# A change to a kernel

A Trainium2 kernel in raw Bass. Each change is traced through the code before it is run; then its result is given, and at the end why.

## The inputs

The reference program's inputs, by name, type and shape:

~~~text
L0_attn_x: float32 [4, 2048, 512]
L0_attn_wq: float32 [512, 512]
L0_attn_wk: float32 [512, 512]
L0_attn_wv: float32 [512, 512]
L0_attn_wo: float32 [512, 512]
L0_ffn_Wq: float32 [512, 512]
L0_ffn_bq: float32 [512]
L0_ffn_Wk: float32 [512, 512]
L0_ffn_bk: float32 [512]
L0_ffn_Wv: float32 [512, 512]
L0_ffn_bv: float32 [512]
L0_ffn_Wp: float32 [512, 512]
L0_ffn_bp: float32 [512]
L0_ffn_Wr: float32 [15, 512]
L0_ffn_br: float32 [15]
L0_ffn_Ws: float32 [2, 512]
L0_ffn_bs: float32 [2]
L0_ffn_temperature: float32 [16, 1, 1]
L0_ffn_query_embedding: float32 [16, 1, 32]
~~~

## The kernel

This version passes the check below. Parts that the changes do not touch are left out, as marked.

~~~python
from contextlib import ExitStack
import concourse.bass as bass
from concourse import mybir
F32 = mybir.dt.float32
F16 = mybir.dt.float16
BF16 = mybir.dt.bfloat16
I32 = mybir.dt.int32
ALU = mybir.AluOpType
ACT = mybir.ActivationFunctionType
AX = mybir.AxisListType
P = 128
B, S, D, H, HD = 4, 2048, 512, 16, 32
HG = P // HD
NG = H // HG
KC = D // P
NIG = B * NG
TT = S // P
NT = B * TT
BT = 4
BN = BT * P
NB = S // BN
QN = 512
NQ = S // QN
NBLK = NIG * NB
W6 = 6 * P
Q_, K_, V_, LQ_, LK_, LV_ = range(6)
NR, NS = 15, 2
NL = NR + NS
# ... lines 29 to 31 left out
NFIN = 5
# ... lines 33 to 44 left out
FIRST, LAST = -NB, NBLK
# ... lines 46 to 49 left out
def prepared(s):
    n = s + NB
    return n if 0 <= n < NBLK else None
def trailing(s):
    p = s + NB - 1
    return p if 0 <= p < NBLK else None
def ended(s):
    return s - 1 if attends(s - 1) else None
# ... lines 58 to 81 stand in the diff
    whi_d, wlo_d = scratch("whi_scratch", [NG, P, 6 * BN]), scratch("wlo_scratch", [NG, P, 6 * BN])
    xhi_d, xlo_d = scratch("xhi_scratch", [NT, P, KC * P]), scratch("xlo_scratch", [NT, P, KC * P])
    ohi_d, olo_d = scratch("ohi_scratch", [NT, P, NG, P]), scratch("olo_scratch", [NT, P, NG, P])
    hhi_d, hlo_d = scratch("hhi_scratch", [NT, P, NG, P]), scratch("hlo_scratch", [NT, P, NG, P])
    rden_d, rdl_d, rq_d = (nc.dram_tensor(name, [HG, BT * P], F32, kind="Internal").ap()
                           for name in ("rden_scratch", "rdl_scratch", "rq_scratch"))
    with ExitStack() as ctx:
# ... lines 89 to 99 left out
        def sb(name, shape, dt=F32):
            off = cursor[0]
            cursor[0] += size(shape, dt)
            return at(name, shape, dt, off)
# ... lines 104 to 109 left out
        bp, bg = sb("bp", [P, D]), sb("bg", [P, NL])
# ... lines 111 to 117 left out
        s_o, s_g, u_o, u_h, u_g = (sb(n, [P, 1]) for n in ("s_o", "s_g", "u_o", "u_h", "u_g"))
# ... lines 119 to 126 left out
        w_hi, w_lo = sb("w_hi", [P, 6, KC, P], F16), sb("w_lo", [P, 6, KC, P], F16)
        x_hi, x_lo = ([sb(f"{n}{i}", [P, BT, KC, P], F16) for i in range(2)] for n in ("x_hi", "x_lo"))
        fin = [sb(f"fin{i}", [P, 2, KC, P], F16) for i in range(NFIN)]
        y = [sb(f"y{i}", [P, D]) for i in range(2)]
# ... lines 131 to 137 stand in the diff
        mrow = sb("mrow", [P, S], F16)
        mone = sb("mone", [P, P], F16)
# ... lines 140 to 148 left out
        hm, rden, rden_c = sb("hm", [P, QN]), sb("rden", [P, QN]), sb("rden_c", [HG * BT, P])
        h_hi, h_lo = sb("h_hi", [P, QN], F16), sb("h_lo", [P, QN], F16)
        qb, sq = sb("qb", [P, BN]), sb("sq", [P, BN])
        rq_c, rq = sb("rq_c", [HG * BT, P]), sb("rq", [P, BN])
# ... lines 153 to 160 left out
        rdl_c, rdl, o1 = sb("rdl_c", [HG * BT, P]), sb("rdl", [P, BN]), sb("o1", [P, BN])
# ... lines 162 to 180 left out
        OUT = 4
        X1, X0, X2 = bank[5], bank[6], bank[7]
# ... lines 183 to 189 left out
        den_out, den_in, rden_out, rden_in, dl_out, dl_in, rdl_out, rdl_in, rq_out, rq_in = (
            sem(n) for n in ("den_out", "den_in", "rden_out", "rden_in", "dl_out", "dl_in", "rdl_out", "rdl_in", "rq_out", "rq_in"))
        settled, pool_const, dve_const, act_const, pool_pow = (
            sem(n) for n in ("settled", "pool_const", "dve_const", "act_const", "pool_pow"))
# ... lines 194 to 202 left out
        k_proj, khi_done, klo_done, ksq_done, kmax_mm, kmax_red = (
            sem(n) for n in ("k_proj", "khi_done", "klo_done", "ksq_done", "kmax_mm", "kmax_red"))
        q_proj, qb_done, ssq_mm, ss_kept, rn_done, rns_done, rq_mm, rq_kept, qs_done, qhi_done, qlo_done = (
            sem(n) for n in ("q_proj", "qb_done", "ssq_mm", "ss_kept", "rn_done", "rns_done", "rq_mm", "rq_kept", "qs_done",
                             "qhi_done", "qlo_done"))
        v_proj, v_kept = sem("v_proj"), sem("v_kept")
        kmx1_ready, bound_turned, bound_dve, flag_ready = (
            sem(n) for n in ("kmx1_ready", "bound_turned", "bound_dve", "flag_ready"))
        ql_proj, kl_proj, ql_part, kl_part, phq_done, phk_done, phk_turned, pk_kept = (
            sem(n) for n in ("ql_proj", "kl_proj", "ql_part", "kl_part", "phq_done", "phk_done", "phk_turned", "pk_kept"))
        scan_done, pz_ready, dl_mm, dl_kept, rdl_done = (sem(n) for n in ("scan_done", "pz_ready", "dl_mm", "dl_kept", "rdl_done"))
        at_done, am_ready, kv_done, kv_kept, state_ready, num_done, num_kept, o1_ready, ohi_done, olo_done = (
            sem(n) for n in ("at_done", "am_ready", "kv_done", "kv_kept", "state_ready", "num_done", "num_kept", "o1_ready", "ohi_done",
                             "olo_done"))
        scan_staged, scan_scored, scan_max, scan_turned, scan_row, scan_dve = (
            sem(n) for n in ("scan_staged", "scan_scored", "scan_max", "scan_turned", "scan_row", "scan_dve"))
        scored, exped, weighted, summed, out_kept, den_done, den_kept, rden_done, hm_done, hhi_done, hlo_done = (
            sem(n) for n in ("scored", "exped", "weighted", "summed", "out_kept", "den_done", "den_kept", "rden_done", "hm_done",
                             "hhi_done", "hlo_done"))
        fin_used, lg_kept, gate_z, gate_exp, gain_ready, f_dve, y_biased, yo_done, y_done = (
            sem(n) for n in ("fin_used", "lg_kept", "gate_z", "gate_exp", "gain_ready", "f_dve", "y_biased", "yo_done", "y_done"))
# ... lines 224 to 234 left out
        def _(sp):
# ... lines 236 to 253 left out
            def load_x(t):
                if t >= 2:
                    sp.wait_ge(x_turned, t - 1)
                sp.dma_start(x_in[t % 2][:], x_d[t // TT, token_rows(t), :]).then_inc(xt_loaded[t % 2], 16)
            def store_x(t):
                sp.wait_ge(xhi_kept, t + 1)
                sp.dma_start(xhi_d[t], xt_hi[t % 2][:].rearrange("p k n -> p (k n)")).then_inc(xt_stored[t % 2], 16)
                sp.wait_ge(xlo_kept, t + 1)
                sp.dma_start(xlo_d[t], xt_lo[t % 2][:].rearrange("p k n -> p (k n)")).then_inc(xt_stored[t % 2], 16)
            def load_block(n):
                first = (n // (NB * NG) * NB + n % NB) * BT
                for i in range(2):
                    sp.wait_ge(xt_stored[i], (first + BT) // 2 * 32)
                if n >= 2:
                    sp.wait_ge(ql_proj, n - 1)
                for tile, src in ((x_hi, xhi_d), (x_lo, xlo_d)):
                    sp.dma_start(tile[n % 2][:].rearrange("p t k n -> p t (k n)"),
                                 src[first:first + BT].rearrange("t p e -> p t e")).then_inc(xb_loaded[n % 2], 16)
            def load_weights(g, *mats):
                for a in mats:
                    sp.dma_start(w_hi[:, a].rearrange("p k n -> p (k n)"), whi_d[g, :, a * BN:(a + 1) * BN]).then_inc(w_loaded[a], 16)
                    sp.dma_start(w_lo[:, a].rearrange("p k n -> p (k n)"), wlo_d[g, :, a * BN:(a + 1) * BN]).then_inc(w_loaded[a], 16)
# ... lines 276 to 278 left out
            def store_o(n):
                sp.wait_ge(ohi_done, n + 1)
                sp.dma_start(ohi_d[block_tiles(n)].rearrange("t p n -> p t n"), o_hi[:].rearrange("p (t n) -> p t n", t=BT)
                             ).then_inc(o_stored, 16)
                sp.wait_ge(olo_done, n + 1)
                sp.dma_start(olo_d[block_tiles(n)].rearrange("t p n -> p t n"), o_lo[:].rearrange("p (t n) -> p t n", t=BT)
                             ).then_inc(o_stored, 16)
            def store_h_hi(m):
                sp.wait_ge(hhi_done, m + 1)
                sp.dma_start(hhi_d[block_tiles(m)].rearrange("t p n -> p t n"), h_hi[:].rearrange("p (t n) -> p t n", t=BT)
                             ).then_inc(h_stored, 16)
            def store_h_lo(m):
                sp.wait_ge(hlo_done, m + 1)
                sp.dma_start(hlo_d[block_tiles(m)].rearrange("t p n -> p t n"), h_lo[:].rearrange("p (t n) -> p t n", t=BT)
                             ).then_inc(h_stored, 16)
# ... lines 294 to 303 left out
            def load_y(t):
                if t >= 2:
                    sp.wait_ge(y_stored[t % 2], t // 2 * 16)
                sp.dma_start(y[t % 2][:], x_d[t // TT, token_rows(t), :]).then_inc(y_loaded[t % 2], 16)
            def store_y(t):
                sp.wait_ge(y_done, t + 1)
                sp.dma_start(out_d[t // TT, token_rows(t), :], y[t % 2][:]).then_inc(y_stored[t % 2], 16)
# ... lines 311 to 325 left out
            def pack(dst, scratch_d, src, out_sem, in_sem, i):
                sp.dma_start(scratch_d, src[::HD, :]).then_inc(out_sem, 16)
                sp.wait_ge(out_sem, (i + 1) * 16)
                sp.dma_start(dst[:], scratch_d.rearrange("h (t n) -> (h t) n", t=BT)).then_inc(in_sem, 16)
            def spread(dst, scratch_d, src, out_sem, in_sem, i, used):
                sp.dma_start(scratch_d.rearrange("h (t n) -> (h t) n", t=BT), src).then_inc(out_sem, 16)
# ... lines 332 to 405 stand in the diff
                sp.wait_ge(xt_stored[i], NT // 2 * 32)
            sp.wait_ge(o_stored, NBLK * 32)
            sp.wait_ge(h_stored, NBLK * 32)
        @block.gpsimd
        def _(pool):
# ... lines 411 to 437 left out
            def add_bias(t):
                pool.wait_ge(y_loaded[t % 2], (t // 2 + 1) * 16)
                g_.tensor_tensor(y[t % 2][:], y[t % 2][:], bp[:], ALU.add).then_inc(y_biased, 1)
            for t in range(TT):
# ... lines 442 to 456 stand in the diff
            s_ = nc.scalar
            act.wait_ge(temp_neg, 1)
            s_.activation(tnt[:], tnt[:], ACT.Exp).then_inc(act_const, 1)
            act.wait_ge(temp_one, 1)
            s_.activation(tnt[:], tnt[:], ACT.Ln).then_inc(act_const, 1)
            for g in range(NG):
                act.wait_ge(wraw_in[g], 16)
                act.wait_ge(n2_done, g)
                s_.activation(wsq[:], w_raw[g][:], ACT.Square).then_inc(wsq_ready, 1)
            act.wait_ge(wop_in, 16)
            act.wait_ge(const_in, N_CONST)
            for i in range(2):
                act.wait_ge(n2_done, NG + i)
                for k in range(2):
                    ins = s_.activation(wsq_flat[:, k * 2 * D:(k + 1) * 2 * D].rearrange("p (a n) -> p a n", a=2),
# ... lines 472 to 506 left out
            def split_q(n):
                g = n // NB % NG
                act.wait_ge(qs_done, n + 1)
                s_.activation(q_hi[n % NRING][:], qb[:], ACT.Identity, bias=c2[:, g:g + 1]).then_inc(qhi_done, 1)
# ... lines 511 to 554 left out
            def keep_out(m):
                act.wait_ge(weighted, (m + 1) * TT)
                act.wait_ge(hlo_done, m)
                s_.activation(hm[:], bank[OUT], ACT.Copy).then_inc(out_kept, 1)
            def keep_den(m):
                act.wait_ge(den_done, m + 1)
                act.wait_ge(hm_done, m)
                s_.activation(rden[:], X2, ACT.Copy).then_inc(den_kept, 1)
            def split_h(m):
                g = m // NB % NG
                act.wait_ge(hm_done, m + 1)
                act.wait_ge(h_stored, m * 32)
                s_.activation(h_hi[:], hm[:], ACT.Identity, bias=bvs[:, g:g + 1]).then_inc(hhi_done, 1)
# ... lines 568 to 582 left out
            def gate_exps(f):
                act.wait_ge(gate_z, f + 1)
                s_.activation(z[:], z[:], ACT.Exp).then_inc(gate_exp, 1)
            def step(s, wide):
                n, p, mp, t = prepared(s), trailing(s), ended(s), norm_tile(s)
                for kt in range(TT):
# ... lines 589 to 616 left out
                    if kt == 8 and n is not None:
                        phi_parts(X0, (kl_proj, n + 1), kl_part, (phq_done, n))
                    if kt == 9 and mp is not None:
                        split_h(mp)
                    if kt == 10 and n is not None:
# ... lines 622 to 644 stand in the diff
                            with act.Fori(0, BT) as j:
                                act.wait_ge(scan_scored, ig * SCANS + h * TT + q * BT + j + 1)
                                act.sem_inc(settled, 1)
                                for i, src in enumerate((q_hi[r], q_lo[r])):
                                    ins = s_.activation(scan_q[rows32(h), i, :], src[rows32(h), bass.ds(j * P, P)], ACT.Copy)
                                ins.then_inc(scan_staged, 1)
                    for s in range(ig * NQ, (ig + 1) * NQ):
                        step(s, True)
                with act.Else():
# ... lines 654 to 661 stand in the diff
            t_ = nc.tensor
            pe.wait_ge(pool_const, POOL_CONST)
            for g in range(NG):
                pe.wait_ge(wsq_ready, g + 1)
                for a in range(2):
                    for k in range(KC):
                        last = t_.matmul(bank[2 * g + a][:, 0:3 * P], ones[:], wsq[:, k, a * 3 * P:(a + 1) * 3 * P],
                                         start=(k == 0), stop=(k == KC - 1))
                last.then_inc(n2_done, 1)
            pe.wait_ge(n2_kept, NG)
            for i in range(2):
                pe.wait_ge(wsq_ready, NG + i + 1)
                for k in range(2):
                    for a in range(2):
                        last = t_.matmul(bank[4 + a], ones[:], wsq_flat[:, (2 * k + a) * D:(2 * k + a + 1) * D],
# ... lines 677 to 716 left out
            def total(m):
                pe.wait_ge(summed, (m + 1) * N_ADDS)
                for h in range(HG):
                    last = t_.matmul(X2[rows32(h), :], ones_v[:], acc[:, h, :], start=True, stop=True)
                last.then_inc(den_done, 1)
# ... lines 722 to 752 left out
            def numerators(p):
                for j in range(BT):
# ... lines 755 to 757 left out
                    for h in range(HG):
                        last = t_.matmul(X1[rows32(h), cols128(j)], vl[:, j, rows32(h)], am[:, h, j, :], start=False, stop=True,
                                         skip_group_check=True)
                last.then_inc(num_done, 1)
            def turn_r(n):
                pe.wait_ge(rns_done, n + 1)
                t_.transpose(X1[0:HG * BT, 0:P], rns[:].rearrange("p h t -> p (h t)"), ident[:]).then_inc(rq_mm, 1)
            def sum_k(n):
                pe.wait_ge(ksq_done, n + 1)
                t_.matmul(X1[0:HG, :], headmask_b[:], ksq[:], start=True, stop=True).then_inc(kmax_mm, 1)
            def turn_phk(n):
                pe.wait_ge(phk_done, n + 1)
# ... lines 770 to 783 stand in the diff
                    pe.wait_ge(fin_loaded[u % NFIN], (u // NFIN + 1) * 32)
                    for k in range(KC):
                        for i, w in ((0, wg_hi), (0, wg_lo), (1, wg_hi)):
                            last = t_.matmul(bk[:, j * NL:(j + 1) * NL], fin[u % NFIN][:, i, k, :], w[:, k, :],
                                             start=(k == 0 and i == 0 and w is wg_hi), stop=(k == KC - 1 and i == 1))
                    last.then_inc(fin_used, 1)
            def score(m, kt, wide):
# ... lines 791 to 794 left out
                for kk, qq in ((kh, qh), (kh, ql), (kl, qh)):
                    for h in range(HG):
                        last = t_.matmul(bank[h], kk[rows32(h), cols128(kt)], qq[rows32(h), :], start=(kk is kh and qq is qh),
# ... lines 798 to 803 left out
            def weigh(m, kt):
                i = m * TT + kt
                pe.wait_ge(exped, 2 * i + 2)
                if kt == 0:
                    pe.wait_ge(out_kept, m)
                for h in range(HG):
                    last = t_.matmul(bank[OUT][rows32(h), :], v[m // NB % 2][:, kt, rows32(h)], prob[i % 3][:, h, :],
                                     start=(kt == 0), stop=(kt == TT - 1))
                last.then_inc(weighted, 1)
            def step(s, wide):
                n, p, mp, t = prepared(s), trailing(s), ended(s), norm_tile(s)
                for kt in range(TT):
# ... lines 816 to 822 left out
                    if kt == 0 and n is not None:
                        pe.wait_ge(dl_kept, n)
                        query(n)
                    if kt == 1:
# ... lines 827 to 834 stand in the diff
                            pe.wait_ge(den_kept, mp + 1)
                        sum_q(n)
                        key(n)
                    if kt == 3 and p is not None:
                        pe.wait_ge(am_ready, 2 * p + 2)
                        pe.wait_ge(dl_kept, p + 1)
# ... lines 841 to 868 left out
                    if kt == 8 and n is not None:
                        project(X0, LK_, n, (2, 3)).then_inc(kl_proj, 1)
                        if n % NB == NB - 1:
                            pe.wait_ge(rq_kept, n + 1)
                            pe.wait_ge(kmx1_ready, n // NB + 1)
                            t_.transpose(X1[0:1, 0:HG], kmx1[:], ident[0:HG, 0:HG]).then_inc(bound_turned, 1)
                    if kt == 9 and n is not None:
                        pe.wait_ge(w_loaded[LQ_], (n // NB + 1) * 32)
# ... lines 877 to 881 left out
                    if kt == 10 and n is not None:
                        project(X2, LQ_, n, (2, 3)).then_inc(ql_proj, 1)
                    if kt == 11:
                        if n is not None:
                            pe.wait_ge(rq_kept, n + 1)
# ... lines 887 to 893 stand in the diff
                    if kt == 12 and out_tile(s) is not None:
                        if n is not None:
                            pe.wait_ge(ql_part, n + 1)
                        if mp is not None:
# ... lines 898 to 903 stand in the diff
                        pe.wait_ge(ql_part, n + 1)
                        if out_tile(s) is not None:
                            pe.wait_ge(yo_done, out_tile(s) + 1)
                        if gate_block(s) is not None:
# ... lines 908 to 917 stand in the diff
                        pe.wait_ge(am_ready, 2 * n + 1)
                        key_query(n, 1)
                        pe.wait_ge(kv_kept, n + 1)
                        if out_tile(s) is not None:
# ... lines 922 to 935 stand in the diff
                        with pe.Fori(0, TT) as r:
                            pe.wait_ge(scan_staged, ig * SCANS + h * TT + r + 2)
                            pe.wait_ge(scan_row, ig * SCANS + h * TT + r + 1)
                            for i in range(4):
                                keys = slice(i * 512, (i + 1) * 512)
                                kh, kl = k_hi[ig % 2], k_lo[ig % 2]
                                for kk, qi in ((kh, 0), (kh, 1), (kl, 0)):
                                    last = t_.matmul(bank[i], scan_q[rows32(h), qi, :], kk[rows32(h), keys],
                                                     start=(kk is kh and qi == 0), stop=(kk is kl))
                            last.then_inc(scan_scored, 1)
                            pe.wait_ge(scan_max, ig * SCANS + h * TT + r + 2)
                            t_.transpose(X1[:, 0:P], scan_m[:], ident[:]).then_inc(scan_turned, 1)
                    pe.wait_ge(scan_row, (ig + 1) * SCANS + 1)
                    for s in range(ig * NQ, (ig + 1) * NQ):
                        step(s, True)
                with pe.Else():
                    pe.sem_inc(scan_scored, SCANS)
# ... lines 953 to 971 stand in the diff
            def linker(sem_):
                count = [0]
                def link(ins):
                    count[0] += 1
                    ins.then_inc(sem_, 1)
# ... lines 977 to 1158 left out
            def split_q(n):
                g = n // NB % NG
                dve.wait_ge(qs_done, n + 1)
                dve.wait_ge(qhi_done, n + 1)
                v_.scalar_tensor_tensor(q_lo[n % NRING][:], qb[:], c2[:, g:g + 1], q_hi[n % NRING][:], ALU.add, ALU.subtract
                                        ).then_inc(qlo_done, 1)
# ... lines 1165 to 1196 left out
            def weigh_z(p):
                dve.wait_ge(phq_done, p + 1)
                v_.tensor_tensor(zc[:], zc[:], phqT[:], ALU.mult).then_inc(pz_ready, 1)
# ... lines 1200 to 1225 left out
            def add_up(m, kt):
                i = m * TT + kt
                dve.wait_ge(exped, 2 * i + 2)
                if kt == 1:
                    dve.wait_ge(den_done, m)
                    v_.tensor_tensor(acc[:], prob[(i - 1) % 3][:], prob[i % 3][:], ALU.add).then_inc(summed, 1)
                else:
                    dve.wait_ge(summed, m * N_ADDS + kt - 1)
                    v_.tensor_tensor(acc[:], acc[:], prob[i % 3][:], ALU.add).then_inc(summed, 1)
            def invert_den(m):
                dve.wait_ge(den_in, (m + 1) * 16)
                v_.reciprocal(rden_c[:], rden_c[:]).then_inc(rden_done, 1)
            def divide_h(m):
                dve.wait_ge(rden_in, (m + 1) * 16)
                dve.wait_ge(out_kept, m + 1)
                v_.tensor_tensor(hm[:], hm[:], rden[:], ALU.mult).then_inc(hm_done, 1)
            def split_h(m):
                g = m // NB % NG
                dve.wait_ge(hhi_done, m + 1)
                dve.wait_ge(h_stored, m * 32)
                v_.scalar_tensor_tensor(h_lo[:], hm[:], bvs[:, g:g + 1], h_hi[:], ALU.add, ALU.subtract).then_inc(hlo_done, 1)
# ... lines 1247 to 1262 stand in the diff
                    ins = v_.max(top8[:, j, :], lg[:, j, 0:NR])
                fl(ins)
                fl(v_.tensor_reduce(smax[:], lg[:, :, NR:NL], AX.X, ALU.max))
                v_.tensor_tensor(z[:, :, 0:NR], lg[:, :, 0:NR], top8[:, :, 0:1].broadcast_to([P, BT, NR]), ALU.subtract)
# ... lines 1267 to 1269 left out
            def gate_gains(f):
# ... lines 1271 to 1275 left out
                fl(v_.tensor_tensor(share[:, :, 0:NS], z[:, :, NR:NL], zrec[:, :, 1:2].broadcast_to([P, BT, NS]), ALU.mult))
                v_.tensor_tensor(share[:, :, 2], share[:, :, 0], share[:, :, 1], ALU.add)
                fl(v_.tensor_tensor(share[:, :, 3], zsum[:, :, 2], zrec[:, :, 0], ALU.mult))
# ... lines 1279 to 1285 stand in the diff
                for kt in range(TT):
                    if kt == 0 and p is not None:
                        mask(p, 1)
                    if kt == 0 and mp is not None:
# ... lines 1290 to 1306 left out
                        phi_k(n)
                    if kt == 10 and n is not None and n % NB == NB - 1 and n < NBLK - 1:
# ... lines 1309 to 1319 stand in the diff
                        mask(n, 0)
                        states(n)
                    if kt == 15 and out_tile(s) is not None:
                        add_h(out_tile(s))
                    if attends(s) and kt >= 2:
                        add_up(s, kt - 1)
# ... lines 1326 to 1333 stand in the diff
                        invert_den(mp)
                    if kt == 6 and n is not None and n % NB == NB - 1:
# ... lines 1336 to 1348 left out
                    if kt == 12 and mp is not None:
                        split_h(mp)
                    if kt == 13 and n is not None:
# ... lines 1352 to 1364 stand in the diff
                            i = ig * SCANS + h * TT + r
                            dve.wait_ge(scan_scored, i + 2)
                            v_.tensor_reduce(rowmax[:], ps[:, 0:4, :], AX.XY, ALU.max).then_inc(scan_dve, 1)
                            dve.wait_ge(scan_dve, i * SCAN_STEPS + 2)
                            v_.tensor_scalar(row32[:], rowmax[:], -1.0 / CROW, shift_c[:, g:g + 1], ALU.mult, ALU.add).then_inc(scan_dve, 1)
# ... lines 1370 to 1375 left out
                            dve.sem_inc(settled, 1)
                            v_.tensor_copy(mrow[h * HD:h * HD + 2, bass.ds(r * P, P)], X1[0:2, 0:P]).then_inc(scan_row, 1)
                with dve.Else():
                    dve.sem_inc(scan_dve, SCAN_STEPS * SCANS)
                    dve.sem_inc(scan_max, SCANS)
# ... lines 1381 to 1393 stand in the diff
    from concourse import mybir as mb
    from concourse.bass_utils import run_bass_kernel_spmd
# ... lines 1396 to 1418 left out
~~~

## The check

Each version is built for the chip and then run in the instruction-level simulator with its race detector on. The run must end, and the outputs must be finite and agree with the reference within bounds. A version can fail by a data race, a semaphore race, a deadlock, NaN or inf, wrong values, a read of memory that it has not written, or a refusal by the build. The simulator fills memory that was never written with NaN and refuses most reads of bytes that still belong to an earlier tile. The race detector takes semaphore waits and drains, with what follows from them, as order. Queue order serves between TensorE's matmuls and transposes, except in the row-tile case below; on another engine it does not order a compute instruction's write after an earlier compute instruction's read, whatever the distance. It also counts as data races, when nothing orders them, two engines on one PSUM bank and 32-partition quadrant, reads included; two matmuls from different row tiles of one tiling mode into one bank and quadrant; and two Pool instructions in which different Q7 cores both read or both write the same 16 partitions, the cores being counted from each operand's start partition. A wait on an engine's compute instruction covers its earlier compute instructions. Most reads of SBUF or PSUM bytes last written under another tensor's name are refused, padding included.

## Change 1, to the kernel above

~~~diff
--- before.py
+++ after.py
@@ -58,24 +58,41 @@
 def norm_tile(s):
     t = TT + s - FIRST
     return t if s >= FIRST and t < NT else None
-N_SPREAD = (B - 1) * NB
+LIGHT = LAST - NB
+LATE = {LIGHT: (4, 8, 12), LIGHT + 1: (4,), LIGHT + 2: (4, 8, 12), LIGHT + 3: (4, 8, 12)}
+N_FIRST = LIGHT - NB * NB
+N_GATED = (B - 1) * NB
+def n_out(s):
+    if s <= LIGHT:
+        return max(s - NB * NB, 0)
+    return N_FIRST + sum(len(LATE[i]) for i in range(LIGHT, min(s, LAST)))
+def out_tiles(s):
+    if LIGHT <= s < LAST:
+        return [(n_out(s) + i, slot) for i, slot in enumerate(LATE[s])]
+    return [(n_out(s), 12)] if n_out(s + 1) > n_out(s) else []
+def out_tile(s):
+    return n_out(s) if s < LIGHT and n_out(s + 1) > n_out(s) else None
 def gate_block(s):
+    if LIGHT + 2 <= s < LAST:
+        return N_GATED + s - LIGHT - 2
     f = (s + 1) // NB - NB
-    return f if (s + 1) % NB == 0 and 0 <= f < N_SPREAD else None
-def out_tile(s):
-    t = s - NB * NB
-    return t if 0 <= t < N_SPREAD * BT else None
+    return f if (s + 1) % NB == 0 and 0 <= f < N_GATED else None
+def gate_slot(s):
+    return 11 if s < LIGHT else 3
+def n_gated(s):
+    return sum(gate_block(i) is not None for i in range(FIRST, min(s, LAST)))
 USES = []
 for s_ in range(FIRST, LAST):
     if gate_block(s_) is not None:
         USES += [("g", gate_block(s_) * BT + j) for j in range(BT)]
-    if out_tile(s_) is not None:
-        USES += [("o", out_tile(s_)), ("h", out_tile(s_))]
-for f_ in range(N_SPREAD, B * NB):
-    USES += [("g", f_ * BT + j) for j in range(BT)]
-    for j_ in range(BT):
-        USES += [("o", f_ * BT + j_), ("h", f_ * BT + j_)]
+    for t_, _ in out_tiles(s_):
+        USES += [("o", t_), ("h", t_)]
+for t_ in range(n_out(LAST), NT):
+    if t_ % BT == 0 and t_ // BT >= n_gated(LAST):
+        USES += [("g", t_ + j) for j in range(BT)]
+    USES += [("o", t_), ("h", t_)]
 USE_AT = {use: i for i, use in enumerate(USES)}
+REST = range(n_out(LAST), NT)
 def build(nc, x_d, w6_d, wop_d, wg_d, bqkv_d, bp_d, bg_d, temp_d, qe_d, out_d):
     def scratch(name, shape):
         return nc.dram_tensor(name, shape, F16, kind="Internal").ap()
@@ -131,7 +148,7 @@
         NZ = NL + TOP
         lg, top8, smax = sb("lg", [P, BT, NL]), sb("top8", [P, BT, 8]), sb("smax", [P, BT, 1])
         z, zsum, zrec = sb("z", [P, BT, NZ]), sb("zsum", [P, BT, 3]), sb("zrec", [P, BT, 2])
-        share, gain, gain_h = sb("share", [P, BT, 4]), sb("gain", [P, BT]), sb("gain_h", [P, BT])
+        share, gain, gain_h = sb("share", [P, BT, 4]), sb("gain", [P, BT]), sb("gain_h", [P, 2, BT])
         ss, rn, rns = sb("ss", [P, BT * HG]), sb("rn", [P, BT * HG]), sb("rns", [P, HG, BT])
         kmx, kmx1, bound4, bound1 = sb("kmx", [HG, NB]), sb("kmx1", [HG, 1]), sb("bound4", [1, HG]), sb("bound1", [1, 1])
         flag = sb("flag", [1, 1], I32)
@@ -332,74 +349,107 @@
                 sp.wait_ge(out_sem, (i + 1) * 16)
                 sp.wait_ge(used, i)
                 sp.dma_start(dst[:], scratch_d.unsqueeze(1).broadcast_to([HG, HD, BT * P])).then_inc(in_sem, 16)
-            for s in range(FIRST, LAST + 1):
-                n, p, mp, t = prepared(s), trailing(s), ended(s), norm_tile(s)
+            for s in range(FIRST, LAST):
+                n, p, mp, t, o, f = prepared(s), trailing(s), ended(s), norm_tile(s), out_tile(s), gate_block(s)
                 more = n is not None and n % NB == NB - 1 and n < NBLK - 1
                 g = (n // NB + 1) % NG if more else None
-                if out_tile(s - 1) is not None:
-                    store_y(out_tile(s - 1))
-                if n is not None and n + 1 < NBLK:
-                    load_block(n + 1)
-                if gate_block(s) is not None:
+                for kt in range(TT):
+                    if kt == 0:
+                        if p is not None:
+                            sp.wait_ge(dl_kept, p + 1)
+                            pack(rdl_c, rdl_d, rdl, dl_out, dl_in, p)
+                        if f is not None:
+                            for j in range(BT):
+                                load_use("g", f * BT + j)
+                        if o is not None:
+                            load_use("o", o)
+                        if more:
+                            sp.wait_ge(q_proj, n + 1)
+                            load_weights(g, Q_)
+                    if kt == 2:
+                        if mp is not None:
+                            sp.wait_ge(den_kept, mp + 1)
+                            pack(rden_c, rden_d, rden, den_out, den_in, mp)
+                        if p is not None:
+                            sp.wait_ge(rdl_done, p + 1)
+                            spread(rdl, rdl_d, rdl_c[:], rdl_out, rdl_in, p, o1_ready)
+                    if kt == 3:
+                        if n_out(s) > n_out(s - 1):
+                            store_y(n_out(s) - 1)
+                        if o is not None:
+                            load_y(o)
+                        if more:
+                            sp.wait_ge(k_proj, n + 1)
+                            load_weights(g, K_)
+                        if n is not None and n + 1 < NBLK:
+                            load_block(n + 1)
+                        if o is not None and f is None:
+                            load_use("h", o)
+                        if t is not None and t + 1 < NT:
+                            load_x(t + 1)
+                    if kt == 5 and mp is not None:
+                        sp.wait_ge(rden_done, mp + 1)
+                        spread(rden, rden_d, rden_c[:], rden_out, rden_in, mp, hm_done)
+                    if kt == 7:
+                        if t is not None:
+                            store_x(t)
+                        if p is not None:
+                            store_o(p)
+                        if more:
+                            sp.wait_ge(v_proj, 2 * n + 2)
+                            load_weights(g, V_, LV_)
+                    if kt == 8:
+                        if n is not None:
+                            sp.wait_ge(rq_kept, n + 1)
+                            spread(rq, rq_d, rq_c[:], rq_out, rq_in, n, qs_done)
+                        if more:
+                            sp.wait_ge(kl_proj, n + 1)
+                            load_weights(g, LK_)
+                    if kt == 11:
+                        if o is not None and f is not None:
+                            load_use("h", o)
+                        if more:
+                            sp.wait_ge(ql_proj, n + 1)
+                            load_weights(g, LQ_)
+                    if kt == 12 and mp is not None:
+                        store_h_hi(mp)
+                        store_h_lo(mp)
+                    if s >= LIGHT:
+                        for to, slot in out_tiles(s):
+                            if kt == slot + 5:
+                                store_y(to)
+                            if kt == slot - 3:
+                                load_y(to)
+                                load_use("o", to)
+                            if kt == slot - 1:
+                                load_use("h", to)
+            r = REST[0]
+            load_y(r)
+            load_use("o", r)
+            load_use("h", r)
+            load_use("o", r + 1)
+            load_use("h", r + 1)
+            store_y(r - 1)
+            load_y(r + 1)
+            load_use("g", r + 2)
+            sp.wait_ge(den_kept, NBLK)
+            pack(rden_c, rden_d, rden, den_out, den_in, NBLK - 1)
+            load_use("g", r + 3)
+            load_use("g", r + 4)
+            sp.wait_ge(rden_done, NBLK)
+            spread(rden, rden_d, rden_c[:], rden_out, rden_in, NBLK - 1, hm_done)
+            load_use("g", r + 5)
+            store_h_hi(NBLK - 1)
+            store_h_lo(NBLK - 1)
+            for t in range(r + 2, NT):
+                if t % BT == 0 and t > r + 2:
                     for j in range(BT):
-                        load_use("g", gate_block(s) * BT + j)
-                if out_tile(s) is not None:
-                    load_y(out_tile(s))
-                if p is not None:
-                    sp.wait_ge(dl_kept, p + 1)
-                    pack(rdl_c, rdl_d, rdl, dl_out, dl_in, p)
-                if out_tile(s) is not None:
-                    load_use("o", out_tile(s))
-                if more:
-                    sp.wait_ge(q_proj, n + 1)
-                    load_weights(g, Q_)
-                if mp is not None:
-                    sp.wait_ge(den_kept, mp + 1)
-                    pack(rden_c, rden_d, rden, den_out, den_in, mp)
-                if p is not None:
-                    sp.wait_ge(rdl_done, p + 1)
-                    spread(rdl, rdl_d, rdl_c[:], rdl_out, rdl_in, p, o1_ready)
-                if out_tile(s) is not None and gate_block(s) is None:
-                    load_use("h", out_tile(s))
-                if t is not None and t + 1 < NT:
-                    load_x(t + 1)
-                if more:
-                    sp.wait_ge(k_proj, n + 1)
-                    load_weights(g, K_)
-                if mp is not None:
-                    sp.wait_ge(rden_done, mp + 1)
-                    spread(rden, rden_d, rden_c[:], rden_out, rden_in, mp, hm_done)
-                if t is not None:
-                    store_x(t)
-                if p is not None:
-                    store_o(p)
-                if more:
-                    sp.wait_ge(v_proj, 2 * n + 2)
-                    load_weights(g, V_, LV_)
-                if n is not None:
-                    sp.wait_ge(rq_kept, n + 1)
-                    spread(rq, rq_d, rq_c[:], rq_out, rq_in, n, qs_done)
-                if more:
-                    sp.wait_ge(kl_proj, n + 1)
-                    load_weights(g, LK_)
-                if out_tile(s) is not None and gate_block(s) is not None:
-                    load_use("h", out_tile(s))
-                if more:
-                    sp.wait_ge(ql_proj, n + 1)
-                    load_weights(g, LQ_)
-                if mp is not None:
-                    store_h_hi(mp)
-                    store_h_lo(mp)
-            for f in range(N_SPREAD, B * NB):
-                for j in range(BT):
-                    load_use("g", f * BT + j)
-                for j in range(BT):
-                    t = f * BT + j
-                    load_use("o", t)
-                    load_use("h", t)
-                    load_y(t)
-                    if t > N_SPREAD * BT:
-                        store_y(t - 1)
+                        load_use("g", t + j)
+                load_use("o", t)
+                load_use("h", t)
+                store_y(t - 2)
+                load_y(t)
+            store_y(NT - 2)
             store_y(NT - 1)
             for i in range(2):
                 sp.wait_ge(y_stored[i], NT // 2 * 16)
@@ -442,15 +492,15 @@
                 rstd_of(t)
             for s in range(FIRST, LAST + 1):
                 n, t = prepared(s), norm_tile(s)
-                if out_tile(s) is not None:
-                    add_bias(out_tile(s))
+                for to, _ in out_tiles(s):
+                    add_bias(to)
                 if t is not None:
                     rstd_of(t)
                 if n is not None:
                     pool.wait_ge(ss_kept, n + 1)
                     pool.wait_ge(rns_done, n)
                     g_.tensor_tensor(rn[:], ss[:], minus_half[:], ALU.pow).then_inc(rn_done, 1)
-            for t in range(N_SPREAD * BT, NT):
+            for t in REST:
                 add_bias(t)
         @block.scalar
         def _(act):
@@ -622,23 +672,24 @@
                         phi_parts(X2, (ql_proj, n + 1), ql_part, (phk_done, n + 1))
                     if kt == 11 and n is not None:
                         keep_pk(n)
-                    if kt == 12:
-                        if n is not None:
-                            split_q(n)
-                        if gate_block(s) is not None:
-                            gate_exps(gate_block(s))
+                    if kt == 12 and n is not None:
+                        split_q(n)
+                    if kt == gate_slot(s) + 1 and gate_block(s) is not None:
+                        gate_exps(gate_block(s))
+                    if kt == 12 and n is not None and n % NB == NB - 1:
+                        act.wait_ge(flag_ready, n // NB + 1)
+                        act.sem_inc(settled, 1)
+                        act.reg_load(wide_reg, flag[0:1, 0:1])
                     if kt == 13 and n is not None:
                         keep_kv(n)
                     if kt == 15 and n is not None:
                         keep_dl(n)
             act.wait_ge(setup_done, 1)
+            wide_reg = act.alloc_register("wide_act")
             for s in range(FIRST, 0):
                 step(s, False)
             for ig in range(NIG):
-                act.wait_ge(flag_ready, ig + 1)
-                act.sem_inc(settled, 1)
-                wide = act.value_load(flag[0:1, 0:1], min_val=0, max_val=1)
-                with act.If(wide):
+                with act.If(wide_reg):
                     for h in range(HG):
                         for q in range(NQ):
                             r = (ig * NQ + q) % NRING
@@ -654,8 +705,10 @@
                     act.sem_inc(scan_staged, SCANS)
                     for s in range(ig * NQ, (ig + 1) * NQ):
                         step(s, False)
-            step(LAST, False)
-            for f in range(N_SPREAD, B * NB):
+            keep_out(NBLK - 1)
+            keep_den(NBLK - 1)
+            split_h(NBLK - 1)
+            for f in range(n_gated(LAST), B * NB):
                 gate_exps(f)
         @block.tensor
         def _(pe):
@@ -770,14 +823,15 @@
                 for j in range(BT):
                     last = t_.transpose(X1[:, cols128(j)], phkT[:, cols128(j)], ident[:])
                 last.then_inc(phk_turned, 1)
-            def branch(dst, use, a):
+            def branch(dst, use, a, ks=range(KC)):
                 u = USE_AT[use]
                 pe.wait_ge(fin_loaded[u % NFIN], (u // NFIN + 1) * 32)
-                for k in range(KC):
+                for k in ks:
                     for i, w in ((0, wop_hi), (0, wop_lo), (1, wop_hi)):
                         last = t_.matmul(dst, fin[u % NFIN][:, i, k, :], w[:, a, k, :], start=(k == 0 and i == 0 and w is wop_hi),
                                          stop=(k == KC - 1 and i == 1))
-                last.then_inc(fin_used, 1)
+                if ks[-1] == KC - 1:
+                    last.then_inc(fin_used, 1)
             def gates(f, bk):
                 for j in range(BT):
                     u = USE_AT["g", f * BT + j]
@@ -827,8 +881,8 @@
                         if p is not None:
                             pe.wait_ge(am_ready, 2 * p + 2)
                         if mp is not None:
-                            if out_tile(s - 1) is not None:
-                                pe.wait_ge(yo_done, out_tile(s - 1) + 1)
+                            pe.wait_ge(yo_done, min(n_out(s), N_FIRST))
+                            pe.wait_ge(lg_kept, n_gated(s))
                             total(mp)
                     if kt == 2 and n is not None:
                         if mp is not None:
@@ -887,7 +941,10 @@
                             if n % NB == NB - 1:
                                 pe.wait_ge(flag_ready, n // NB + 1)
                             turn_phk(n)
-                        if gate_block(s) is not None:
+                            if n % NB == NB - 1:
+                                pe.sem_inc(settled, 1)
+                                pe.reg_load(wide_reg, flag[0:1, 0:1])
+                        if out_tile(s) is not None and gate_block(s) is not None:
                             pe.wait_ge(kl_part, n + 1)
                             pe.wait_ge(crow_ready, min(n // NB + 2, NIG))
                             gates(gate_block(s), X0)
@@ -898,6 +955,19 @@
                             pe.wait_ge(den_kept, mp + 1)
                         pe.wait_ge(yo_done, out_tile(s))
                         branch(X2, ("o", out_tile(s)), 0)
+                    if s >= LIGHT:
+                        if kt == gate_slot(s) and gate_block(s) is not None:
+                            pe.wait_ge(den_kept, mp + 1)
+                            gates(gate_block(s), X2)
+                        for to, slot in out_tiles(s):
+                            if kt in (slot, slot + 1):
+                                pe.wait_ge(yo_done, to)
+                                branch(X0, ("o", to), 0, (0, 1) if kt == slot else (2, 3))
+                            if kt in (slot + 2, slot + 3):
+                                if p is not None:
+                                    pe.wait_ge(num_kept, p + 1)
+                                pe.wait_ge(y_done, to)
+                                branch(X1, ("h", to), 1, (0, 1) if kt == slot + 2 else (2, 3))
                     if kt == 13 and n is not None:
                         key_values(n)
                         pe.wait_ge(phq_done, n + 1)
@@ -908,10 +978,7 @@
                             pe.wait_ge(lg_kept, gate_block(s) + 1)
                         key_query(n, 0)
                     if kt == 14 and out_tile(s) is not None:
-                        if n is not None:
-                            pe.wait_ge(kv_kept, n + 1)
-                        elif p is not None:
-                            pe.wait_ge(num_kept, p + 1)
+                        pe.wait_ge(kv_kept, n + 1)
                         pe.wait_ge(y_done, out_tile(s))
                         branch(X1, ("h", out_tile(s)), 1)
                     if kt == 15 and n is not None:
@@ -922,14 +989,12 @@
                             pe.wait_ge(y_done, out_tile(s) + 1)
                         linear_den(n)
             mean_k(0)
+            wide_reg = pe.alloc_register("wide_pe")
             for s in range(FIRST, 0):
                 step(s, False)
             for ig in range(NIG):
-                pe.wait_ge(flag_ready, ig + 1)
-                pe.sem_inc(settled, 1)
-                wide = pe.value_load(flag[0:1, 0:1], min_val=0, max_val=1)
                 pe.wait_ge(qlo_done, (ig + 1) * NB)
-                with pe.If(wide):
+                with pe.If(wide_reg):
                     pe.wait_ge(exped, ig * NQ * TT * 2)
                     pe.wait_ge(dl_kept, (ig + 1) * NB)
                     for h in range(HG):
@@ -953,19 +1018,19 @@
                     pe.sem_inc(scan_turned, SCANS)
                     for s in range(ig * NQ, (ig + 1) * NQ):
                         step(s, False)
-            step(LAST, False)
-            pe.wait_ge(den_kept, NBLK)
-            pe.wait_ge(y_done, N_SPREAD * BT)
-            pe.wait_ge(am_ready, 2 * NBLK)
-            for f in range(N_SPREAD, B * NB):
-                pe.wait_ge(lg_kept, f)
-                gates(f, X0)
-                for j in range(BT):
-                    t = f * BT + j
-                    pe.wait_ge(yo_done, t)
-                    branch(X2, ("o", t), 0)
-                    pe.wait_ge(y_done, t)
-                    branch(X1, ("h", t), 1)
+            weigh(NBLK - 1, TT - 1)
+            for t in REST:
+                if t % BT == 0 and t // BT >= n_gated(LAST):
+                    pe.wait_ge(den_kept, NBLK)
+                    pe.wait_ge(lg_kept, t // BT)
+                    gates(t // BT, X2)
+                pe.wait_ge(yo_done, t)
+                branch(X0, ("o", t), 0)
+                if t == REST[0]:
+                    pe.wait_ge(lg_kept, n_gated(LAST))
+                    total(NBLK - 1)
+                pe.wait_ge(y_done, t)
+                branch(X1, ("h", t), 1)
         @block.vector
         def _(dve):
             v_ = nc.vector
@@ -1247,16 +1312,16 @@
             def add_o(t):
                 dve.wait_ge(fin_used, USE_AT["o", t] + 1)
                 dve.wait_ge(y_biased, t + 1)
-                v_.scalar_tensor_tensor(y[t % 2][:], X2, u_o[:, 0:1], y[t % 2][:], ALU.mult, ALU.add).then_inc(yo_done, 1)
+                v_.scalar_tensor_tensor(y[t % 2][:], X2 if t < N_FIRST else X0, u_o[:, 0:1], y[t % 2][:], ALU.mult, ALU.add).then_inc(yo_done, 1)
             def add_h(t):
                 dve.wait_ge(fin_used, USE_AT["h", t] + 1)
                 dve.wait_ge(yo_done, t + 1)
-                v_.scalar_tensor_tensor(y[t % 2][:], X1, gain_h[:, t % BT:t % BT + 1], y[t % 2][:], ALU.mult, ALU.add
+                v_.scalar_tensor_tensor(y[t % 2][:], X1, gain_h[:, t // BT % 2, t % BT:t % BT + 1], y[t % 2][:], ALU.mult, ALU.add
                                         ).then_inc(y_done, 1)
             def gate_logits(f):
                 dve.wait_ge(fin_used, USE_AT["g", f * BT + BT - 1] + 1)
                 for j in range(BT):
-                    ins = v_.scalar_tensor_tensor(lg[:, j, :], X0[:, j * NL:(j + 1) * NL], u_g[:, 0:1], bg[:], ALU.mult, ALU.add)
+                    ins = v_.scalar_tensor_tensor(lg[:, j, :], (X0 if f < N_GATED else X2)[:, j * NL:(j + 1) * NL], u_g[:, 0:1], bg[:], ALU.mult, ALU.add)
                 ins.then_inc(lg_kept, 1)
                 dve.wait_ge(lg_kept, f + 1)
                 for j in range(BT):
@@ -1279,7 +1344,7 @@
                 fl(v_.tensor_tensor(share[:, :, 2], share[:, :, 2], share[:, :, 0], ALU.mult))
                 fl(v_.scalar_tensor_tensor(share[:, :, 3], share[:, :, 3], 2.0 * TOP, share[:, :, 1], ALU.mult, ALU.mult))
                 fl(v_.scalar_tensor_tensor(gain[:], share[:, :, 2], 2.0, share[:, :, 3], ALU.mult, ALU.add))
-                v_.tensor_scalar(gain_h[:], gain[:], u_h[:, 0:1], None, ALU.mult).then_inc(gain_ready, 1)
+                v_.tensor_scalar(gain_h[:, f % 2, :], gain[:], u_h[:, 0:1], None, ALU.mult).then_inc(gain_ready, 1)
                 dve.wait_ge(gain_ready, f + 1)
             def step(s):
                 n, p, mp, t = prepared(s), trailing(s), ended(s), norm_tile(s)
@@ -1309,11 +1374,10 @@
                         shift_k(n // NB + 1)
                     if kt == 11 and n is not None:
                         phi_q(n)
-                    if kt == 12:
-                        if gate_block(s) is not None:
-                            gate_logits(gate_block(s))
-                        if n is not None:
-                            weigh_z(n)
+                    if kt == gate_slot(s) + 1 and gate_block(s) is not None:
+                        gate_logits(gate_block(s))
+                    if kt == 12 and n is not None:
+                        weigh_z(n)
                     if kt == 13 and out_tile(s) is not None:
                         add_o(out_tile(s))
                     if kt == 14 and n is not None:
@@ -1326,8 +1390,18 @@
                     if kt == 3:
                         if t is not None:
                             normalise(t)
-                        if gate_block(s - 1) is not None:
-                            gate_gains(gate_block(s - 1))
+                    if kt == gate_slot(s) + 2 and gate_block(s) is not None:
+                        gate_gains(gate_block(s))
+                    if s >= LIGHT:
+                        for to, slot in out_tiles(s):
+                            if kt == slot + 1:
+                                add_o(to)
+                            if kt == slot + 3:
+                                add_h(to)
+                    if kt == 12 and n is not None and n % NB == NB - 1:
+                        dve.wait_ge(flag_ready, n // NB + 1)
+                        dve.sem_inc(settled, 1)
+                        dve.reg_load(wide_reg, flag[0:1, 0:1])
                     if kt == 4 and n is not None:
                         scale_rn(n)
                     if kt == 5 and mp is not None:
@@ -1352,13 +1426,11 @@
                         split_q(n)
             v_.memset(kvm[:], 0.0).then_inc(kvm_cleared, 1)
             shift_k(0)
+            wide_reg = dve.alloc_register("wide_dve")
             for s in range(FIRST, 0):
                 step(s)
             for ig in range(NIG):
-                dve.wait_ge(flag_ready, ig + 1)
-                dve.sem_inc(settled, 1)
-                wide = dve.value_load(flag[0:1, 0:1], min_val=0, max_val=1)
-                with dve.If(wide):
+                with dve.If(wide_reg):
                     g = ig % NG
                     for h in range(HG):
                         with dve.Fori(0, TT) as r:
@@ -1381,13 +1453,21 @@
                     dve.sem_inc(scan_row, SCANS)
                 for s in range(ig * NQ, (ig + 1) * NQ):
                     step(s)
-            step(LAST)
-            for f in range(N_SPREAD, B * NB):
-                gate_logits(f)
-                gate_gains(f)
-                for j in range(BT):
-                    add_o(f * BT + j)
-                    add_h(f * BT + j)
+            add_up(NBLK - 1, TT - 1)
+            r = REST[0]
+            add_o(r)
+            add_h(r)
+            invert_den(NBLK - 1)
+            add_o(r + 1)
+            add_h(r + 1)
+            divide_h(NBLK - 1)
+            split_h(NBLK - 1)
+            for t in range(r + 2, NT):
+                if t % BT == 0:
+                    gate_logits(t // BT)
+                    gate_gains(t // BT)
+                add_o(t)
+                add_h(t)
 def kernel(**inputs):
     import numpy as np
     import concourse.bacc as bacc
~~~

### Trace

1. Hunks in order.
   - Schedule helpers: `LIGHT`, `LATE`, `n_out`, `out_tiles`, `gate_slot`, `USES`, `REST`.
   - `gain_h` grows to `[P, 2, BT]`, 16 more bytes per partition.
   - The SP loop is rewritten by `kt`: DMAs on `y`, `fin`, `rden`, `rdl`, `rq`, and stores to `out_d`.
   - Pool: `add_bias` follows `out_tiles`.
   - ACT: `gate_exps` moves, `wide_reg` is loaded at `kt == 12`, and a short tail replaces `step(LAST)`.
   - PE: `branch` takes `ks`. Gates of late blocks go to X2, late "o" to X0 and "h" to X1. There is a register load and a new tail.
   - DVE: `add_o` and `gate_logits` choose a bank, `gain_h` is indexed by parity, `gate_gains` moves, and there is a new tail.

2. Constants: NB = 4, NBLK = 64, NT = 64, TT = 16, so FIRST = -4, LAST = 64, LIGHT = 60, N_FIRST = 44, N_GATED = 12. `n_out` gives 43 at s = 59, 44 at 60, 47 at 61, 48 at 62, 51 at 63 and 54 at 64. Tiles per late step:
   - s = 60: 44, 45, 46 at slots 4, 8, 12.
   - s = 61: 47 at slot 4.
   - s = 62: 48, 49, 50.
   - s = 63: 51, 52, 53.

   REST is 54..63. Gates: f = 0 at s = 15, f = 11 at s = 59, f = 12 at 62, f = 13 at 63, so `n_gated(LAST)` is 14. The tail gates t = 56 and 60, which matches both `USES` and the PE and DVE tails.

3. Does SP load `fin` slots in `USES` order? At s = 62, `kt` 0 loads g48..g51. Then `kt` 1 loads o48, 3 h48, 5 o49, 7 h49, 9 o50 and 11 h50. The tail goes o54, h54, o55, h55, g56..g59, then o56, h56 and onward. The order agrees.

4. Is h in DRAM for late tiles? Tiles 48..51 need the last head group's block 60. It ends in step 61 and `store_h_hi` goes at `kt` 12 there, before s = 62. Tiles 52..55 need block 61, stored in step 62. Blocks 62 and 63 are stored in step 63 and in the tail. The loads come after, though the body of `load_use` is left out.

5. Is `gain_h` overwritten early? Block 12 writes half 0 at s = 62, `kt` 5. Block 13 writes half 1 at s = 63, `kt` 5, while tile 51 reads half 0 at `kt` 7. Block 14 writes half 0 after 51 is done in DVE program order, and `yo_done`/`y_done` and `gain_ready` waits surround it. The parity split keeps them apart.

6. PSUM. At s = 62, `gates(12, X2)` waits `den_kept` >= mp + 1 = 62, so ACT has read X2. `total(mp)` of s = 63 waits `lg_kept` >= `n_gated(63)` = 13, which covers DVE's read. For late tiles after 44, `branch(X0, ...)` waits `yo_done` >= `to`, so the previous reader of X0 is finished; for tile 44 that reader is `mask(63, 1)`, covered by `am_ready` >= 128 at `kt` 1 and 3. Splitting k 0,1 and 2,3 keeps `start` only at k = 0 and one `fin_used`. `branch(X1, ...)` waits `y_done` >= `to`, and `num_kept` for p = 63 at s = 60. These banks are ordered.

7. `y` buffers and their stores. `load_y(t)` waits `y_stored[t % 2]` >= t // 2 * 16. There are two sites for `store_y` in a late step: `if kt == slot + 5: store_y(to)`, and at `kt == 3` the line `if n_out(s) > n_out(s - 1): store_y(n_out(s) - 1)`. By hand:
   - s = 60, `kt` 3: 44 > 43, so `store_y(43)`, the tile of s = 59. `kt` 9 stores 44 and `kt` 13 stores 45. Tile 46 has slot + 5 = 17, outside the loop.
   - s = 61, `kt` 3: 47 > 44, so `store_y(46)`, the missing one. `kt` 9: slot 4 + 5, so `store_y(47)`.
   - s = 62, `kt` 3: 48 > 47, so `store_y(47)`.
   - s = 63, `kt` 3: 51 > 48, so `store_y(50)`, whose slot 12 had left it over.

   Tile 47 appears twice, because step 61 is the only late step whose last slot is 4 and not 12.

8. Does something order the two stores of tile 47? Both run `sp.wait_ge(y_done, 48)` and then write `out_d[47 // TT, token_rows(47), :]` from `y[1]`. The first is issued at s = 61, `kt` 9. After it, the rest of s = 61 waits on the h path (`store_h_hi(60)`, `store_h_lo(60)`). In s = 62, `kt` 0 loads gates, `kt` 1 does `load_y(48)`, which waits `y_stored[0]` (parity 0), and o48. `kt` 2 waits `den_kept` and packs `rden`. No wait names `y_stored[1]`. Both are DMAs from SP, and the Trainium skill's page "DMA: Bandwidth & Descriptors" states that DMAs on the same queue are not ordered and that only the completion semaphore orders them. So two writes of the same DRAM rows stand with no wait on `y_stored[1]` between them. They carry equal bytes, but an overlap of writes that nothing orders would still be a data race.

9. What follows from it? `load_y(49)` at s = 62, `kt` 5 waits `y_stored[1]` >= 24 * 16 = 384. Odd tiles 1..47 stored once give exactly 384, so the wait does not require the second store of 47 to have finished reading `y[1]`. That wait does not by itself order the load's write of `y[1]` after that read. The final wait of 512 is short of the real total of 528. That wait comes after the DRAM overlap.

10. Other `y` loads: `load_y(46)` at s = 60, `kt` 9 waits 368, and `store_y(44)` goes first in the same `kt`, since slot 4 precedes slot 12 in the list. In the tail, `load_y(54)` waits `y_stored[0]` >= 432, met by evens 0..52, with 52 stored at `kt` 13. `store_y(53)` precedes `load_y(55)`. No cycle shows.

11. Registers: each engine waits `flag_ready` before `reg_load` at n % NB == NB - 1, and PE does so at `kt` 11 before `turn_phk`. The last load is at s = 59 (n = 63) and the first, at s = -1, precedes ig = 0. The lines that raise `flag_ready` are left out, so the placement is not tested further. The `gain_h` growth is negligible.

12. Weighing: the schedule, banks and gain halves hold as far as printed. The duplicate `store_y(47)` is unconditional, being decided by Python while the kernel is built, and no wait on `y_stored[1]` stands between the two writers. The forecast is a data race on the `out_d` rows of tile 47, then on `y[1]`.

Verdict before the run: it fails with a data race (chance of passing: 4 in 100).

### Result

The version deadlocked.

~~~text
DeadlockException: Deadlock detected!
simulate(): machine quiescent with 55 timeline(s) still parked — deadlock:
  core 0 I-105587: parked on SemWait { wait: SyncWait { sync_type: semaphore, id: 238, ant_name: Some("fin_used"), wait_mode: sem_ge_imm, wait_value: Some(4), wait_reg: None }, receive_overhead_ns: 7 }
  core 0 I-11107: parked on SemWait { wait: SyncWait { sync_type: semaphore, id: 240, ant_name: Some("gate_z"), wait_mode: sem_ge_imm, wait_value: Some(1), wait_reg: None }, receive_overhead_ns: 8 }
  core 0 I-1235: parked on SemWait { wait: SyncWait { sync_type: semaphore, id: 237, ant_name: Some("hlo_done"), wait_mode: sem_ge_imm, wait_value: Some(15), wait_reg: None }, receive_overhead_ns: 0 }
[cut]
~~~

## Trying a fix

The cut message shows three waits: `fin_used` at 4, `gate_z` at 1, `hlo_done` at 15. In step 15 `gate_block(15)` is 0 and `gate_logits(0)` waits `USE_AT["g", 3] + 1` = 4. But `n_out(15)` and `n_out(16)` are both 0, so `out_tile(15)` is None. The changed PE line `if out_tile(s) is not None and gate_block(s) is not None:` skips `gates(0, X0)`, and nothing raises `fin_used`. DVE parks, ACT lacks `gate_z`, and SP waits in `store_h_lo(14)` for DVE's later `split_h(14)`. PE must issue every early gate block once; `s < LIGHT` supplies this and leaves late blocks to their own branch. The duplicate `store_y(47)` of steps 7 to 9 lies behind it: the `kt == 3` store must take only tiles whose slot + 5 leaves the loop.

~~~diff
--- before.py
+++ after.py
@@ -375,5 +375,5 @@
                             spread(rdl, rdl_d, rdl_c[:], rdl_out, rdl_in, p, o1_ready)
                     if kt == 3:
-                        if n_out(s) > n_out(s - 1):
+                        if out_tiles(s - 1) and out_tiles(s - 1)[-1][1] + 5 >= TT:
                             store_y(n_out(s) - 1)
                         if o is not None:
@@ -945,5 +945,5 @@
                                 pe.sem_inc(settled, 1)
                                 pe.reg_load(wide_reg, flag[0:1, 0:1])
-                        if out_tile(s) is not None and gate_block(s) is not None:
+                        if s < LIGHT and gate_block(s) is not None:
                             pe.wait_ge(kl_part, n + 1)
                             pe.wait_ge(crow_ready, min(n // NB + 2, NIG))
~~~

Gate block 0 now raises `fin_used` to 4 in step 15, and blocks 1 to 11 are issued as before. Tile 47 is stored only in step 61, while 43, 46 and 50 keep their store at `kt` 3, so each parity counts 32 stores, 512 in all. The remaining risk is in the late steps, never reached by the run: left-out lines around `num_kept`, `load_use` and the tail could hide another race. The printed schedule counts out. Chance of passing: 77 in 100.

The patched version passed the check.

The run confirms that the deadlock is gone and that the whole schedule, late steps and tail included, passes the check; the patched version was not run on a chip. The patch cures the missing gate matmuls and gives up no part of the change. Both hunks ran together, so the store hunk is not proven alone. Tile 47's duplicate could also be mended by dropping its `kt == slot + 5` store and keeping the one at `kt == 3`.

## Why change 1 failed

The deciding rule is in the code: a semaphore wait needs its increment. DVE decides on `gate_logits` by `gate_block(s)` alone, so PE has to emit `gates` under a condition that is true in the same steps. Before the change PE also tested `gate_block(s)` alone, and the None of `out_tile(15)` did no harm. A chip would hang too: the increment is missing from the program.

The trace in hindsight. Step 2 computed "f = 0 at s = 15" but never set it beside `out_tile(15)`. Step 1 passed over the added `out_tile(s) is not None` condition, and step 6 examined only the late gates in X2. Gate 0 was thus assumed to be issued. Evaluating both helpers at s = 15 shows a consumer on DVE with no producer on PE. Step 10's "No cycle shows" covered only `y` loads, and step 12 let the schedule stand "as far as printed", though this fault is in printed lines.

The duplicate `store_y(47)` of steps 7 to 9 recounts correctly (384, and 528 against 512). It is a real second fault in the code, but its second store comes at s = 62, far behind the stop at s = 15. No run reported it as a race, and the patched version removes it. Ranking it first was the forecast's error.

To carry over. When a rewritten schedule gives producer and consumer engines different build-time conditions for one item, evaluate both at the first item and at each boundary, and count the consumer's semaphore target against the increments emitted.
